# A change to a kernel

A Trainium2 kernel in raw Bass for eight cores. Each change is traced through the code before it is run; then its result is given, and at the end why.

## The inputs

From the reference program:

~~~python
kernel_name = 'mk_seq_preln_d1_jaxref_1024_330d30'
def setup_inputs(seed: int = 0):
    np.random.seed(seed)
    _w = jnp.asarray
    def _L0_attn_setup():
        import jax, jax.numpy as jnp
        import numpy as np
        KEY_DIM = 64
        key = jax.random.key(seed)
        ks = jax.random.split(key, 5)
        B, N, D, H, K, V = (2, 2048, 1024, 16, 64, 64)
        scale = 0.02
        return {'x': jax.random.normal(ks[0], (B, N, D), dtype=jnp.float32), 'query_proj': jax.random.normal(ks[1], (H, K, D), dtype=jnp.float32) * scale, 'key_proj': jax.random.normal(ks[2], (D, K), dtype=jnp.float32) * scale, 'value_proj': jax.random.normal(ks[3], (D, V), dtype=jnp.float32) * scale, 'output_proj': jax.random.normal(ks[4], (D, H, V), dtype=jnp.float32) * scale}
    _L0_attn_in = _L0_attn_setup()
    def _L0_ffn_setup():
        import jax, jax.numpy as jnp
        import numpy as np
        D_MODEL = 1024
        M = 64
        INNER = 16
        key = jax.random.key(seed)
        ks = jax.random.split(key, 9)
        def init(k, shape, fan_in):
            bound = 1.0 / np.sqrt(fan_in)
            return jax.random.uniform(k, shape, jnp.float32, -bound, bound)
        x = jax.random.normal(ks[0], (16, 4096, D_MODEL), dtype=jnp.float32)
        Win = init(ks[1], (D_MODEL, M), D_MODEL)
        bin_ = init(ks[2], (M,), D_MODEL)
        W1 = init(ks[3], (M, INNER), 1)
        b1 = init(ks[4], (M, INNER), 1)
        W2 = init(ks[5], (M, INNER), INNER)
        b2 = init(ks[6], (M,), INNER)
        Wout = init(ks[7], (M, D_MODEL), M)
        bout = init(ks[8], (D_MODEL,), M)
        return {'x': x, 'Win': Win, 'bin_': bin_, 'W1': W1, 'b1': b1, 'W2': W2, 'b2': b2, 'Wout': Wout, 'bout': bout}
    _L0_ffn_in = _L0_ffn_setup()
    _d = {
        "L0_attn_x": _L0_attn_in["x"],
        "L0_attn_query_proj": _L0_attn_in["query_proj"],
        "L0_attn_key_proj": _L0_attn_in["key_proj"],
        "L0_attn_value_proj": _L0_attn_in["value_proj"],
        "L0_attn_output_proj": _L0_attn_in["output_proj"],
        "L0_ffn_Win": _L0_ffn_in["Win"],
        "L0_ffn_bin_": _L0_ffn_in["bin_"],
        "L0_ffn_W1": _L0_ffn_in["W1"],
        "L0_ffn_b1": _L0_ffn_in["b1"],
        "L0_ffn_W2": _L0_ffn_in["W2"],
        "L0_ffn_b2": _L0_ffn_in["b2"],
        "L0_ffn_Wout": _L0_ffn_in["Wout"],
        "L0_ffn_bout": _L0_ffn_in["bout"],
    }
    _x0 = _d["L0_attn_x"]
    _d["L0_attn_x"] = jax.random.normal(jax.random.fold_in(jax.random.key(seed), 1), (4, 4096, 1024), dtype=_x0.dtype)
    del _x0
    return _d
~~~

## The kernel

This version passes the check below. Lines that stand in the diff are not repeated here, as marked.

~~~python
import contextlib
import numpy as np
import ml_dtypes
import concourse.bass as bass
import concourse.mybir as mybir
from concourse.bass_utils import run_bass_kernel_spmd
from concourse.alu_op_type import AluOpType as ALU
F32 = mybir.dt.float32
BF16 = mybir.dt.bfloat16
AF = mybir.ActivationFunctionType
D = 1024
DCH = 8
NOWN = 2048
NFULL = 4096
NHP = 8
NK = 4
NTW = 512
NTILES = 32
NSLAB = 8
# ... lines 20 to 28 stand in the diff
    SEG_AT.append(SEG_AT[-1] + _b - _a)
NG = SEG_AT[-1]
# ... lines 31 to 63 stand in the diff
    def wait_ge(self, *a, **k):
        return self
    then_inc = matmul = transpose = tensor_copy = tensor_scalar = tensor_tensor = wait_ge
    scalar_tensor_tensor = bn_stats = bn_aggr = wait_ge
def pace(pe_side, dve_side):
    at = {}
    now = [-2]
    def note(name, value):
        at[name, value] = now[0]
    def ok(need, lag):
        return all(v <= 0 or at.get((name, v), 1 << 30) <= now[0] - lag for name, v in need)
    pe, dve = pe_side(Dry(), note), dve_side(Dry(), note)
    head = {"pe": next(pe), "dve": next(dve)}
    counts = {"pe0": {}, "pe1": {}, "dve0": {}, "dve1": {}}
# ... lines 78 to 83 stand in the diff
        if g + 2 < NG:
            k, hp, a, b = SEGS[SEG_OF[g + 2]]
            mc = a + g + 2 - SEG_AT[SEG_OF[g + 2]]
# ... lines 87 to 116 stand in the diff
    x_own = nc.dram_tensor("x_own", [NOWN, D], F32, kind="ExternalInput").ap()
    x_oth = nc.dram_tensor("x_oth", [NOWN, D], F32, kind="ExternalInput").ap()
    wq_d = nc.dram_tensor("wq", [NHP, 128, DCH * 128], F32, kind="ExternalInput").ap()
    wk_d = nc.dram_tensor("wk", [128, DCH * 128], F32, kind="ExternalInput").ap()
    wv_d = nc.dram_tensor("wv", [128, DCH * 64], F32, kind="ExternalInput").ap()
    wp_d = nc.dram_tensor("wp", [128, DCH * D], F32, kind="ExternalInput").ap()
    win_d = nc.dram_tensor("win2", [128, DCH * 128], F32, kind="ExternalInput").ap()
    wout_d = nc.dram_tensor("wout2", [128, D], F32, kind="ExternalInput").ap()
    w1p_d = nc.dram_tensor("w1p", [128, 8], F32, kind="ExternalInput").ap()
    b1p_d = nc.dram_tensor("b1p", [128, 8], F32, kind="ExternalInput").ap()
    w2p_d = nc.dram_tensor("w2p", [128, 8], F32, kind="ExternalInput").ap()
    bin2_d = nc.dram_tensor("bin2", [128, 1], F32, kind="ExternalInput").ap()
    b2h_d = nc.dram_tensor("b2h", [128, 1], F32, kind="ExternalInput").ap()
# ... lines 130 to 136 stand in the diff
    def xtile(i):
        return xo_r[i] if i < OTILES else xt_r[i - OTILES]
    st = contextlib.ExitStack()
    with st:
        def sbuf(name, shape, dt):
            return st.enter_context(nc.sbuf_tensor(name, shape, dt))
        def psum(name, shape):
            return st.enter_context(nc.psum_tensor(name, shape, F32))
        def sem(name):
            return st.enter_context(nc.semaphore("sem_" + name))
        wqb = sbuf("wqb", [128, NHP, DCH, 128], BF16)
        wpb = sbuf("wpb", [128, DCH, D], BF16)
        wkb = sbuf("wkb", [128, DCH, 128], BF16)
        wvb = sbuf("wvb", [128, DCH, 64], BF16)
        winb = sbuf("winb", [128, DCH, 128], BF16)
        woutb = sbuf("woutb", [128, D], BF16)
        identb = sbuf("identb", [128, 128], BF16)
        boutbc = sbuf("boutbc_s", [128, D], F32)
        w1p = sbuf("w1p_s", [128, 8], F32)
        b1p = sbuf("b1p_s", [128, 8], F32)
        b1adj = sbuf("b1adj", [128, 8], F32)
        w2p = sbuf("w2p_s", [128, 8], F32)
        bin2 = sbuf("bin2_s", [128, 1], F32)
        b2h = sbuf("b2h_s", [128, 1], F32)
        mhalf = sbuf("mhalf", [128, 1], F32)
        lnst = sbuf("lnst", [128, 4, 12], F32)
        lnmv = sbuf("lnmv", [128, 4, 2], F32)
# ... lines 164 to 199 stand in the diff
        b1s = sem("b1adj_set")
        bns = sem("bn_stats")
        agg = sem("ln_aggr")
        nrm = sem("normed")
# ... lines 204 to 222 stand in the diff
                free = ("sev", n - 1)
                if kind in ("tr", "rt"):
                    li = a if kind == "tr" else NTILES + a
# ... lines 226 to 233 stand in the diff
                        if j == 4:
                            yield []
                        r = te.transpose(view[:, j * 128:(j + 1) * 128],
                                         r1u[:, li % 2, j * 128:(j + 1) * 128], identb[:])
                elif kind == "K":
# ... lines 239 to 245 stand in the diff
                        r = te.matmul(bank[:], wkb[:, j, :], r1t[:, slab_buf(a), j, :],
                                      start=(j == 0), stop=(j == DCH - 1))
                elif kind == "V":
# ... lines 249 to 255 stand in the diff
                        for j in range(DCH):
                            r = te.matmul(bank[:, sl * 64:(sl + 1) * 64],
                                          r1t[:, slab_buf(a), j, sl * 128:(sl + 1) * 128],
                                          wvb[:, j, :], start=(j == 0), stop=(j == DCH - 1))
                elif kind == "Q":
# ... lines 261 to 279 stand in the diff
                        r = te.matmul(bank[:], ot[:, blk % 2, c, t * 128:(t + 1) * 128],
                                      wpb[:, c, b * 512:(b + 1) * 512],
                                      start=(c == 0), stop=(c == DCH - 1))
                elif kind == "s2":
# ... lines 284 to 290 stand in the diff
                        r = te.matmul(bank[:], winb[:, j, :], r2t[:, j, :],
                                      start=(j == 0), stop=(j == DCH - 1))
                else:
                    blk, t = a // 4, a % 4
# ... lines 295 to 327 stand in the diff
            v.wait_ge(xl[q], tile_val(li))
            v.bn_stats(lnst[:, q, 0:6], xbuf[:, q, 0:512])
            v.bn_stats(lnst[:, q, 6:12], xbuf[:, q, 512:1024]).then_inc(bns, 1)
            v.wait_ge(bns, li + 1)
            v.bn_aggr(lnmv[:, q, :], lnst[:, q, :]).then_inc(agg, 1)
# ... lines 333 to 338 stand in the diff
            stats = norms = 0
            late = []
            for n, (kind, a, b) in enumerate(USES):
                if kind not in ("op", "rt", "s2", "fo"):
                    ahead = [u[1] for u in USES[n:n + 3] if u[0] == "tr"]
                    while ahead and stats <= ahead[-1]:
                        yield []
                        ln_stats(v, stats)
                        stats += 1
# ... lines 348 to 357 stand in the diff
                if kind == "tr":
                    v.tensor_copy(r1t[:, slab_buf(a // 4), :, (a % 4) * 128:(a % 4 + 1) * 128],
                                  bank[:, :].bitcast(BF16).rearrange("p (j t) -> p j t", t=128)
                                  ).then_inc(sev, 1)
# ... lines 362 to 371 stand in the diff
                        v.wait_ge(xl[t], tile_val(NTILES + a))
                    xh = xbuf[:, t, b * 512:(b + 1) * 512]
                    v.tensor_tensor(xh, xh, bank[:], op=ALU.add).then_inc(sev, 1)
                elif kind == "rt":
                    t = a % 4
                    v.tensor_copy(r2t[:, :, t * 128:(t + 1) * 128],
                                  bank[:, :].bitcast(BF16).rearrange("p (j t) -> p j t", t=128)
                                  ).then_inc(sev, 1)
                elif kind == "s2":
                    v.tensor_copy(s2sb, bank[:]).then_inc(sev, 1)
                else:
                    t = a % 4
                    v.wait_ge(bad, a + 1)
                    xh = xbuf[:, t, b * 512:(b + 1) * 512]
                    v.tensor_tensor(xh, xh, bank[:], op=ALU.add).then_inc(sev, 1)
                note("sev", n + 1)
                if late and kind != "rt":
                    li = late.pop()
                    yield [("agg", li + 1)]
                    ln_norm(v, li)
                    note("nrm", li + 1)
# ... lines 393 to 399 stand in the diff
                if kind == "rt" and late:
                    li = late.pop()
                    yield [("agg", li + 1)]
                    ln_norm(v, li)
# ... lines 404 to 419 stand in the diff
                        elif 1 < p < 7:
                            v.wait_ge(gac, 6 * a + p - 1)
                            v.tensor_tensor(gacc[p % 2], gacc[(p + 1) % 2], hh, op=ALU.add).then_inc(gac, 1)
                        elif p == 7:
                            v.wait_ge(gac, 6 * a + 6)
                            v.tensor_tensor(g2b[:], gacc[0], hh, op=ALU.add).then_inc(g2c, 1)
                    note("g2c", a + 1)
        counts = pace(pe_side, dve_side)
        def run(gen, n):
            for _ in range(n):
                next(gen, None)
        block = st.enter_context(nc.Block())
        @block.tensor
        def _(te):
# ... lines 434 to 449 stand in the diff
                    for hh in range(2):
                        mm = te.matmul(sps[g % 2][:, hh * 512:(hh + 1) * 512],
# ... lines 452 to 513 stand in the diff
        def rstd_of(e, li):
            q = li % 4
            e.wait_ge(agg, li + 1)
            e.tensor_scalar(lnve[:, q, :], lnmv[:, q, 1:2], EPS, None, op0=ALU.add).then_inc(veps, 1)
            e.wait_ge(veps, li + 1)
            e.tensor_tensor(rstd[:, q, :], lnve[:, q, :], mhalf[:], op=ALU.pow).then_inc(rsd, 1)
        def add_bout(e, t):
            e.wait_ge(nrm, NTILES + t + 1)
            e.tensor_tensor(xbuf[:, t % 4, :], xbuf[:, t % 4, :], boutbc[:], op=ALU.add).then_inc(bad, 1)
        @block.gpsimd
        def _(e):
# ... lines 525 to 533 stand in the diff
                if 1 <= i < NHP:
                    e.dma_start(wqb[:, i], wq_d[i].rearrange("p (j m) -> p j m", m=128)).then_inc(wql[i], 16)
                if i == 20:
# ... lines 537 to 543 stand in the diff
                    if t % 4:
# ... lines 545 to 596 stand in the diff
    if "nc" not in _NC_CACHE:
        _NC_CACHE["nc"] = build_nc()
    return _NC_CACHE["nc"]
def host_prep(inputs):
    f = np.float32
    x = np.asarray(inputs["L0_attn_x"], f)
    Wq = np.asarray(inputs["L0_attn_query_proj"], f)
    Wk = np.asarray(inputs["L0_attn_key_proj"], f)
    Wv = np.asarray(inputs["L0_attn_value_proj"], f)
    Wp = np.asarray(inputs["L0_attn_output_proj"], f)
    Win = np.asarray(inputs["L0_ffn_Win"], f)
    bin_ = np.asarray(inputs["L0_ffn_bin_"], f)
    W1 = np.asarray(inputs["L0_ffn_W1"], f)
    b1 = np.asarray(inputs["L0_ffn_b1"], f)
    W2 = np.asarray(inputs["L0_ffn_W2"], f)
    b2 = np.asarray(inputs["L0_ffn_b2"], f)
    Wout = np.asarray(inputs["L0_ffn_Wout"], f)
    bout = np.asarray(inputs["L0_ffn_bout"], f)
    def chunks(w):
        return np.ascontiguousarray(w.reshape(DCH, 128, -1).transpose(1, 0, 2).reshape(128, -1))
    wq = Wq.transpose(2, 0, 1).reshape(DCH, 128, NHP, 128)
    common = {
        "wq": np.ascontiguousarray(wq.transpose(2, 1, 0, 3).reshape(NHP, 128, D)),
        "wk": chunks(np.concatenate([Wk, Wk], axis=1)),
        "wv": chunks(Wv),
        "wp": chunks(Wp.transpose(1, 2, 0).reshape(D, D)),
        "win2": chunks(np.concatenate([Win, Win], axis=1)),
        "wout2": np.ascontiguousarray(np.concatenate([Wout, Wout], axis=0)),
        "w1p": np.ascontiguousarray(np.concatenate([W1[:, 0::2], W1[:, 1::2]], axis=0)),
        "b1p": np.ascontiguousarray(np.concatenate([b1[:, 0::2], b1[:, 1::2]], axis=0)),
        "w2p": np.ascontiguousarray(np.concatenate([W2[:, 0::2], W2[:, 1::2]], axis=0)),
        "bin2": np.ascontiguousarray(np.concatenate([bin_, bin_])[:, None]),
        "b2h": np.ascontiguousarray(np.concatenate([b2, np.zeros(64, f)])[:, None]),
        "boutbc": np.ascontiguousarray(np.broadcast_to(bout, (128, D))),
        "ident": np.eye(128, dtype=ml_dtypes.bfloat16),
    }
    in_maps = []
    for c in range(8):
        b, h = c // 2, c % 2
        m = dict(common)
        m["x_own"] = np.ascontiguousarray(x[b, h * NOWN:(h + 1) * NOWN])
        m["x_oth"] = np.ascontiguousarray(x[b, (1 - h) * NOWN:(2 - h) * NOWN])
        in_maps.append(m)
    return in_maps
def kernel(**inputs):
    in_maps = host_prep(inputs)
    nc = _get_nc()
    res = run_bass_kernel_spmd(nc, in_maps, core_ids=list(range(8)))
    out = np.empty((4, 4096, 1024), np.float32)
    for c in range(8):
        b, h = c // 2, c % 2
        out[b, h * NOWN:(h + 1) * NOWN] = np.asarray(res.results[c]["out"])
    return out
~~~

## The check

Each version is built for the chip and then run in the instruction-level simulator with its race detector on. The run must end, and the outputs must be finite and agree with the reference within bounds. A version can fail by a data race, a semaphore race, a deadlock, NaN or inf, wrong values, a read of memory that it has not written, or a refusal by the build. The simulator fills memory that was never written with NaN and refuses most reads of bytes that still belong to an earlier tile.

## Change 1, to the kernel above

~~~diff
--- before.py
+++ after.py
@@ -20,9 +20,9 @@
 OTILES = 16
 EPS = 1e-5
 NPT = 8
-Z_RECIP = 6
-Z_NORM = 14
-SEGS = [(0, hp, 8 * part, 8 * part + 8) for part in range(4) for hp in range(NHP)]
+SEGS = [(0, 0, 0, 4), (0, 1, 0, 4), (0, 0, 4, 8), (0, 1, 4, 8)]
+SEGS += [(0, hp, 0, 8) for hp in range(2, NHP)]
+SEGS += [(0, hp, 4 * sl, 4 * sl + 4) for sl in range(2, NSLAB) for hp in range(NHP)]
 SEGS += [(k, hp, 0, 32) for k in range(1, NK) for hp in range(NHP)]
 SEG_AT = [0]
 for _k, _hp, _a, _b in SEGS:
@@ -31,33 +31,45 @@
 SEG_OF = [s for s in range(len(SEGS)) for _ in range(SEG_AT[s + 1] - SEG_AT[s])]
 def last_part(s):
     return SEGS[s][3] == 32
-def halves_at(s, r):
-    early = {3: [0], 4: [1, 2], 5: [3], 6: [4], 7: [5, 6]}
-    if r in early:
-        return early[r]
-    return [r - 1] if 8 <= r <= SEG_AT[s + 1] - SEG_AT[s] else []
+def pv_at(s, r):
+    d = 1 if SEGS[s][0] == 0 else 2
+    if r < d:
+        return []
+    if r < 3 * d:
+        return list(range(3 * (r - d), 3 * (r - d) + 3))
+    return [2 * r, 2 * r + 1]
 def phase_a_order():
     def slab(s):
         return [("tr", i, 0) for i in range(4 * s, 4 * s + 4)] + [("K", s, 0)]
     def q(k, *chunks):
         return [("Q", k, c) for c in chunks]
-    o = slab(0) + q(0, 0) + [("V", 0, 0)] + q(0, 1, 2) + slab(1) + [("V", 1, 0)]
-    o += q(0, 3, 4) + slab(2) + [("V", 2, 0)] + q(0, 5, 6) + slab(3) + [("V", 3, 0)] + q(0, 7)
-    for s in range(4, NSLAB):
-        o += slab(s) + q(1, 2 * (s - 4)) + [("V", s, 0)] + q(1, 2 * (s - 4) + 1)
-    return o
-def output_order(b, qk):
-    q = [("Q", qk, c) for c in range(NHP)] if qk < NK else [()] * NHP
+    o = slab(0) + q(0, 0) + [("V", 0, 0)] + q(0, 1) + slab(1) + [("V", 1, 0)]
+    o += q(0, 2, 3, 4, 5, 6, 7)
+    for s in range(2, NSLAB):
+        o += slab(s) + [("V", s, 0)]
+    return o + q(1, 0) + [("ot", 0, hp) for hp in range(NHP - 1)]
+def output_order(b):
+    k = b + 1
     op = [[("op", 4 * b + t, h) for h in range(2)] for t in range(4)]
     rt = [("rt", 4 * b + t, 0) for t in range(4)]
     fo = [("fo", 4 * b + t, h) for t in range(4) for h in range(2)]
-    o = q[0:2] + op[0] + [q[2]] + op[1] + [q[3], rt[0]] + op[2] + [q[4], rt[1]] + op[3]
-    o += [q[5], rt[2], q[6], rt[3], ("s2", b, 0), q[7]] + fo
-    return [u for u in o if u]
+    part = [op[0], op[1], rt[0:1] + op[2], rt[1:2] + op[3], rt[2:4], [("s2", b, 0)], fo[0:4], fo[4:8]]
+    o = []
+    for j in range(NHP):
+        if k < NK:
+            o += [("Q", k, j + 1)] if j < NHP - 1 else [("Q", k + 1, 0)] if k + 1 < NK else []
+        if j or k == NK:
+            o += [("ot", k, j - 1)] if k < NK else [("ot", b, NHP - 1)] if j == 0 else []
+        else:
+            o += [("ot", b, NHP - 1)]
+        o += part[j]
+    return o
 USES = phase_a_order()
 for _b in range(NK):
-    USES += output_order(_b, _b + 2)
+    USES += output_order(_b)
 USE_NO = {u: n for n, u in enumerate(USES)}
+ACT_USES = [n for n, u in enumerate(USES) if u[0] == "tr" and u[1] < 4]
+N_ACT = len(ACT_USES)
 def slab_buf(s):
     return s if s < 4 else 4 if s % 2 == 0 else 0
 class Dry:
@@ -78,6 +90,7 @@
     def run(which, gen, where):
         counts[where][now[0]] = counts[where].get(now[0], 0) + 1
         head[which] = next(gen, None)
+    credit = 0
     for g in range(-2, NG + 1):
         now[0] = g
         want = []
@@ -87,30 +100,27 @@
             want.append(("sev", USE_NO["Q", k, hp] + 1))
             want.append(("sev", USE_NO["K", mc // 4, 0] + 1))
         if 0 <= g < NG:
-            k, hp, a, b = SEGS[SEG_OF[g]]
-            want.append(("sev", USE_NO["V", (a + g - SEG_AT[SEG_OF[g]]) // 4, 0] + 1))
+            s = SEG_OF[g]
+            for h in pv_at(s, g - SEG_AT[s]):
+                want.append(("sev", USE_NO["V", (SEGS[s][2] + h // 2) // 4, 0] + 1))
         for s in range(len(SEGS)):
-            if last_part(s) and g == SEG_AT[s + 1] + Z_NORM:
-                note("otm", 8 * SEGS[s][0] + SEGS[s][1] + 1)
+            if last_part(s) and g == SEG_AT[s + 1]:
+                note("onr", 8 * SEGS[s][0] + SEGS[s][1] + 1)
         while not ok(want, 0):
             if head["pe"] is not None and ok(head["pe"], 0):
                 run("pe", pe, "pe0")
             else:
-                assert ok(head["dve"], 0), (g, head)
+                assert head["dve"] is not None and ok(head["dve"], 0), (g, head)
                 run("dve", dve, "dve0")
         if g < 0 or g >= NG:
             continue
         s = SEG_OF[g]
-        r = g - SEG_AT[s]
-        n = 3 - len(halves_at(s, r)) * 2 if r > 0 else 1
-        if s >= 32 and r % 3 == 0:
-            n = min(n, 0)
-        for _ in range(n):
+        halves = len(pv_at(s, g - SEG_AT[s]))
+        for _ in range({0: 2, 2: 1, 3: 0}[halves]):
             if head["pe"] is not None and ok(head["pe"], 1):
                 run("pe", pe, "pe1")
-        for _ in range(0 if r < 2 else 1):
-            if head["dve"] is not None and ok(head["dve"], 1):
-                run("dve", dve, "dve1")
+        if g + 1 != SEG_AT[s + 1] and head["dve"] is not None and ok(head["dve"], 1):
+            run("dve", dve, "dve1")
     return counts
 def build_nc():
     nc = bass.Bass("TRN2", target_bir_lowering=False)
@@ -130,7 +140,6 @@
     bout_d = nc.dram_tensor("boutbc", [128, D], F32, kind="ExternalInput").ap()
     ident_d = nc.dram_tensor("ident", [128, 128], BF16, kind="ExternalInput").ap()
     out_d = nc.dram_tensor("out", [NOWN, D], F32, kind="ExternalOutput").ap()
-    rz_d = nc.dram_tensor("rz", [NK * NHP, 2 * NTW], F32, kind="Internal").ap()
     xo_r = x_own.rearrange("(t p) d -> t p d", p=128)
     xt_r = x_oth.rearrange("(t p) d -> t p d", p=128)
     out_r = out_d.rearrange("(t p) d -> t p d", p=128)
@@ -164,36 +173,36 @@
         lnve = sbuf("lnve", [128, 4, 1], F32)
         rstd = sbuf("rstd", [128, 4, 1], F32)
         k2t = sbuf("k2t", [128, NFULL], BF16)
-        vab = sbuf("vab", [128, 32, 129], BF16)
+        vab = sbuf("vab", [128, 32, 65], BF16)
         r1t = sbuf("r1t", [128, 5, DCH, NTW], BF16)
         qt = sbuf("qt", [128, 2, NHP, NTW], BF16)
         ot = sbuf("ot", [128, 2, NHP, NTW], BF16)
         ptu = sbuf("ptu", [128, NPT, 1024], BF16)
         xbuf = sbuf("xbuf", [128, 4, D], F32)
         r1u = sbuf("r1u", [128, 2, D], BF16)
-        oun = sbuf("oun", [128, 8, 2, NTW], F32)
-        zrow = sbuf("zrow", [128, 2, 8], F32)
-        zrec = sbuf("zrec", [128, 2, 8], F32)
-        rcpb = sbuf("rcpb", [128, 2, NTW], F32)
+        oacc = sbuf("oacc", [128, NHP, 2, 260], F32)
+        zrec = sbuf("zrec", [128, 2, 2, 4, 1], F32)
+        on = sbuf("on", [128, 2, 4, 128], BF16)
         g2b = sbuf("g2b", [128, NTW], BF16)
+        s2sb = sbuf("s2sb", [128, NTW], F32)[:, :]
+        hz = [sbuf(f"hz{q}", [128, NTW], F32)[:, :] for q in range(2)]
+        hr = [sbuf(f"hr{q}", [128, NTW], F32)[:, :] for q in range(2)]
+        gacc = [sbuf(f"gacc{q}", [128, NTW], F32)[:, :] for q in range(2)]
+        warm = sbuf("warm", [128, 1], F32)
         r2t = r1t[:, 4]
-        s2sb = oun[:, 2, 0, :]
-        hz = [oun[:, 2, 1, :], oun[:, 3, 0, :]]
-        hr = [oun[:, 3, 1, :], oun[:, 4, 0, :]]
-        gacc = [oun[:, 4, 1, :], oun[:, 5, 0, :]]
         sps = [psum("spa", [128, 1024]), psum("spb", [128, 1024])]
-        obk = [psum("oA", [128, NTW]), psum("oB", [128, NTW])]
+        obk = psum("ob", [128, 1024])
         side = [psum("sda", [128, NTW]), psum("sdb", [128, NTW])]
+        osum = obk[:, :].rearrange("p (h x) -> p h x", h=2)[:, :, 0:260]
         idl = sem("ident_load")
         small = sem("small_loads")
         xl = [sem(f"xload{q}") for q in range(4)]
         wkl, wvl, wpl, winl, woutl = (sem(n + "_load") for n in ("wk", "wv", "wp", "win", "wout"))
         wql = [sem(f"wq_load{c}") for c in range(NHP)]
-        zgat = [sem(f"z_gathered{q}") for q in range(2)]
-        zwr = [sem(f"recip_written{q}") for q in range(2)]
-        zbc = [sem(f"recip_broadcast{q}") for q in range(2)]
+        boutl = sem("bout_load")
         ost = [sem(f"ostore{q}") for q in range(4)]
         pset = sem("pool_set")
+        wset = sem("warm_set")
         veps = sem("var_eps")
         rsd = sem("rstd_set")
         bad = sem("bout_added")
@@ -204,19 +213,24 @@
         sev = sem("side_evac")
         oev = sem("o_evac")
         rcp = sem("z_recip")
-        otm = sem("o_normed")
+        onr = sem("o_normed")
         ffn = sem("ffn_op")
         gac = sem("g_accum")
         g2c = sem("g2_cast")
         ex = sem("exped")
         smm = sem("s_mm")
         smd = sem("side_mm")
-        pvh = sem("pv_first_half")
+        sea = sem("side_evac_act")
         pvd = sem("pv_mm")
         def tile_val(li):
             return 16 * (li // 4 + 1)
-        def z_val(n):
-            return n // 2 + 1
+        def wait_ev(e, n):
+            if n in ACT_USES:
+                e.wait_ge(sea, ACT_USES.index(n) + 1)
+            elif n >= 0:
+                e.wait_ge(sev, ev_val(n))
+        def ev_val(n):
+            return n + 1 - sum(1 for u in ACT_USES if u <= n)
         def pe_side(te, note):
             for n, (kind, a, b) in enumerate(USES):
                 bank = side[n % 2]
@@ -226,8 +240,7 @@
                     yield [free, ("nrm", li + 1)]
                     if n == 0:
                         te.wait_ge(idl, 16)
-                    if n >= 2:
-                        te.wait_ge(sev, n - 1)
+                    wait_ev(te, n - 2)
                     te.wait_ge(nrm, li + 1)
                     view = bank[:, :].bitcast(BF16)
                     for j in range(DCH):
@@ -239,7 +252,7 @@
                     yield [("sev", n)]
                     if a == 0:
                         te.wait_ge(wkl, 16)
-                    te.wait_ge(sev, n)
+                    wait_ev(te, n - 1)
                     for j in range(DCH):
                         if j:
                             yield []
@@ -249,7 +262,7 @@
                     yield [free]
                     if a == 0:
                         te.wait_ge(wvl, 16)
-                    te.wait_ge(sev, n - 1)
+                    wait_ev(te, n - 2)
                     for sl in range(4):
                         if sl:
                             yield []
@@ -261,19 +274,27 @@
                     yield [free]
                     if a == 0:
                         te.wait_ge(wql[b], 16)
-                    te.wait_ge(sev, n - 1)
+                    wait_ev(te, n - 2)
                     for j in range(DCH):
                         if j:
                             yield []
                         r = te.matmul(bank[:], wqb[:, b, j, :], r1t[:, a, j, :],
                                       start=(j == 0), stop=(j == DCH - 1))
+                elif kind == "ot":
+                    yield [free, ("onr", 8 * a + b + 1)]
+                    wait_ev(te, n - 2)
+                    te.wait_ge(onr, 8 * a + b + 1)
+                    view = bank[:, :].bitcast(BF16)
+                    for c in range(4):
+                        r = te.transpose(view[:, c * 128:(c + 1) * 128], on[:, b % 2, c, :], identb[:])
                 elif kind == "op":
                     blk, t = a // 4, a % 4
-                    yield [free, ("otm", 8 * (blk + 1))]
+                    done = USE_NO["ot", blk, NHP - 1]
+                    yield [free, ("sev", done + 1)]
                     if a == 0 and b == 0:
                         te.wait_ge(wpl, 16)
-                    te.wait_ge(sev, n - 1)
-                    te.wait_ge(otm, 8 * (blk + 1))
+                    wait_ev(te, n - 2)
+                    wait_ev(te, done)
                     for c in range(DCH):
                         if c:
                             yield []
@@ -284,7 +305,7 @@
                     yield [("sev", n)]
                     if a == 0:
                         te.wait_ge(winl, 16)
-                    te.wait_ge(sev, n)
+                    wait_ev(te, n - 1)
                     for j in range(DCH):
                         if j:
                             yield []
@@ -295,33 +316,25 @@
                     yield [free, ("g2c", blk + 1)]
                     if a == 0 and b == 0:
                         te.wait_ge(woutl, 16)
-                    te.wait_ge(sev, n - 1)
+                    wait_ev(te, n - 2)
                     te.wait_ge(g2c, blk + 1)
                     r = te.matmul(bank[:], g2b[:, t * 128:(t + 1) * 128],
                                   woutb[:, b * 512:(b + 1) * 512], start=True, stop=True)
                 r.then_inc(smd, 1)
                 note("smd", n + 1)
+                if n in ACT_USES:
+                    note("sev", n + 1)
         def pv_half(te, s, h):
             k, hp, a, b = SEGS[s]
-            p = h // 2
-            swap = (h + p) % 2
             n = SEG_AT[s + 1] - SEG_AT[s]
-            if h % 2:
-                te.wait_ge(pvh, SEG_AT[s] // 2 + p + 1)
-            for g in (SEG_AT[s] + 2 * p, SEG_AT[s] + 2 * p + 1):
-                mc = a + g - SEG_AT[s]
-                for rg in range(2):
-                    hd = rg ^ swap
-                    rows = slice(64 * rg, 64 * rg + 64)
-                    lhs = vab[rows, mc, 64:129] if hd == 0 else vab[rows, mc, 0:128]
-                    o = obk[0][0:65, :] if hd == 0 else obk[1][:]
-                    r = te.matmul(o, lhs, ptu[rows, g % NPT, hd * 512:(hd + 1) * 512],
-                                  start=(h == 0 and g == SEG_AT[s]),
-                                  stop=(h == n - 1 and g == SEG_AT[s] + n - 1),
-                                  skip_group_check=True)
-            if h % 2 == 0:
-                r.then_inc(pvh, 1)
-            elif h == n - 1:
+            i, hd = h // 2, h % 2
+            g = SEG_AT[s] + i
+            for c in range(4):
+                r = te.matmul(osum[:, hd, c * 65:(c + 1) * 65],
+                              ptu[:, g % NPT, hd * 512 + c * 128:hd * 512 + (c + 1) * 128],
+                              vab[:, a + i, :], start=(i == 0 and c == 0), stop=(i == n - 1),
+                              skip_group_check=True)
+            if h == 2 * n - 1:
                 r.then_inc(pvd, 1)
         def ln_stats(v, li):
             q = li % 4
@@ -333,6 +346,9 @@
         def ln_norm(v, li):
             q = li % 4
             v.wait_ge(rsd, li + 1)
+            before = USE_NO.get(("tr", li - 2, 0))
+            if before in ACT_USES:
+                v.wait_ge(smd, before + 1)
             v.tensor_scalar(r1u[:, li % 2, :], xbuf[:, q, :], lnmv[:, q, 0:1], rstd[:, q, :],
                             op0=ALU.subtract, op1=ALU.mult).then_inc(nrm, 1)
         def dve_side(v, note):
@@ -348,10 +364,13 @@
                         note("agg", stats)
                     ahead = [u[1] for u in USES[n:n + 2] if u[0] == "tr"]
                     while ahead and norms <= ahead[-1]:
-                        yield [("agg", norms + 1)]
+                        before = USE_NO.get(("tr", norms - 2, 0), -1)
+                        yield [("agg", norms + 1), ("smd", before + 1)]
                         ln_norm(v, norms)
                         norms += 1
                         note("nrm", norms)
+                if n in ACT_USES:
+                    continue
                 bank = side[n % 2]
                 yield [("smd", n + 1)]
                 v.wait_ge(smd, n + 1)
@@ -362,10 +381,12 @@
                 elif kind == "K":
                     v.tensor_copy(k2t[:, a * 512:(a + 1) * 512], bank[:]).then_inc(sev, 1)
                 elif kind == "V":
-                    v.tensor_copy(vab[:, 4 * a:4 * a + 4, 64:128],
+                    v.tensor_copy(vab[:, 4 * a:4 * a + 4, 0:64],
                                   bank[:, 0:256].rearrange("p (m d) -> p m d", d=64)).then_inc(sev, 1)
                 elif kind == "Q":
                     v.tensor_copy(qt[:, a % 2, b, :], bank[:]).then_inc(sev, 1)
+                elif kind == "ot":
+                    v.tensor_copy(ot[:, a % 2, b, :], bank[:, :].bitcast(BF16)[:, 0:512]).then_inc(sev, 1)
                 elif kind == "op":
                     t = a % 4
                     if b == 0:
@@ -393,7 +414,7 @@
                 if kind == "op" and b == 1:
                     li = NTILES + a
                     yield []
-                    v.wait_ge(sev, n + 1)
+                    v.wait_ge(sev, ev_val(n))
                     ln_stats(v, li)
                     note("agg", li + 1)
                     late.append(li)
@@ -404,16 +425,19 @@
                     note("nrm", li + 1)
                 if kind == "s2":
                     f = 16 * a
-                    v.wait_ge(sev, n + 1)
+                    v.wait_ge(sev, ev_val(n))
                     for p in range(8):
                         yield []
                         z, hh = hz[p % 2], hr[p % 2]
                         v.tensor_scalar(z, s2sb, w1p[:, p:p + 1], b1adj[:, p:p + 1],
                                         op0=ALU.mult, op1=ALU.add).then_inc(ffn, 1)
+                        yield []
                         v.wait_ge(ffn, f + 2 * p + 1)
                         v.tensor_scalar(hh, z, 0.0, w2p[:, p:p + 1], op0=ALU.max,
                                         op1=ALU.mult).then_inc(ffn, 1)
-                        v.wait_ge(ffn, f + 2 * p + 2)
+                        if p:
+                            yield []
+                            v.wait_ge(ffn, f + 2 * p + 2)
                         if p == 1:
                             v.scalar_tensor_tensor(gacc[1], hr[0], b2h[:], hh, op0=ALU.add,
                                                    op1=ALU.add).then_inc(gac, 1)
@@ -434,16 +458,16 @@
             gen = pe_side(te, lambda *a: None)
             next(gen)
             te.wait_ge(pset, 1)
-            for g in range(-2, NG + 1):
+            for g in range(-2, NG):
                 run(gen, counts["pe0"].get(g, 0))
                 if g + 2 < NG:
                     s = SEG_OF[g + 2]
                     k, hp, a, b = SEGS[s]
                     r = g + 2 - SEG_AT[s]
                     if r == 0:
-                        te.wait_ge(sev, USE_NO["Q", k, hp] + 1)
+                        wait_ev(te, USE_NO["Q", k, hp])
                     if k == 0 and hp == 0 and (a + r) % 4 == 0:
-                        te.wait_ge(sev, USE_NO["K", (a + r) // 4, 0] + 1)
+                        wait_ev(te, USE_NO["K", (a + r) // 4, 0])
                     if g >= 0:
                         te.wait_ge(ex, g + 1)
                     mc = a + r
@@ -452,62 +476,66 @@
                                        k2t[hh * 64:hh * 64 + 64, mc * 128:(mc + 1) * 128],
                                        qt[hh * 64:hh * 64 + 64, k % 2, hp, :], start=True, stop=True)
                     mm.then_inc(smm, 1)
-                elif g >= 0:
-                    te.wait_ge(ex, min(g + 1, NG))
-                for s in sorted({SEG_OF[max(g - 1, 0)], SEG_OF[min(max(g, 0), NG - 1)]}):
-                    for h in halves_at(s, g - SEG_AT[s]):
-                        k, hp, a, b = SEGS[s]
+                else:
+                    te.wait_ge(ex, g + 1)
+                if g >= 0:
+                    s = SEG_OF[g]
+                    k, hp, a, b = SEGS[s]
+                    for h in pv_at(s, g - SEG_AT[s]):
                         if h == 0 and s > 0:
-                            te.wait_ge(oev, s)
-                        if k == 0 and hp == 0 and h % 4 == 0:
-                            te.wait_ge(sev, USE_NO["V", (a + h) // 4, 0] + 1)
+                            before = SEGS[s - 1]
+                            if before[0] == 0:
+                                te.wait_ge(oev, s)
+                            else:
+                                te.wait_ge(onr, 8 * before[0] + before[1] + 1)
+                        if k == 0 and hp == 0 and h % 8 == 0:
+                            wait_ev(te, USE_NO["V", (a + h // 2) // 4, 0])
                         pv_half(te, s, h)
                 run(gen, counts["pe1"].get(g, 0))
             run(gen, 1 << 20)
         def o_out(v, s):
             k, hp, a, b = SEGS[s]
-            q = hp if k == 0 else hp % 2
             v.wait_ge(pvd, s + 1)
-            if a == 0:
-                v.tensor_copy(oun[0:65, q, 0, :], obk[0][0:65, :])
-                v.tensor_copy(oun[:, q, 1, :], obk[1][:]).then_inc(oev, 1)
-            else:
-                v.tensor_tensor(oun[0:65, q, 0, :], oun[0:65, q, 0, :], obk[0][0:65, :], op=ALU.add)
-                v.tensor_tensor(oun[:, q, 1, :], oun[:, q, 1, :], obk[1][:], op=ALU.add).then_inc(oev, 1)
-        def z_recip(v, s):
-            k, hp, a, b = SEGS[s]
-            n = 8 * k + hp
-            v.wait_ge(zgat[n % 2], 32 * z_val(n))
-            v.reciprocal(zrec[:, n % 2, :], zrow[:, n % 2, :]).then_inc(rcp, 1)
-        def o_norm(v, s):
-            k, hp, a, b = SEGS[s]
-            n = 8 * k + hp
-            q = hp if k == 0 else hp % 2
-            v.wait_ge(zbc[n % 2], 32 * z_val(n))
-            v.tensor_tensor(ot[0:64, k % 2, hp, :], oun[0:64, q, 0, :], rcpb[0:64, n % 2, :], op=ALU.mult)
-            v.tensor_tensor(ot[64:128, k % 2, hp, :], oun[64:128, q, 1, :], rcpb[64:128, n % 2, :],
-                            op=ALU.mult).then_inc(otm, 1)
+            if k == 0:
+                if a == 0:
+                    v.tensor_copy(oacc[:, hp], osum).then_inc(oev, 1)
+                else:
+                    v.tensor_tensor(oacc[:, hp], oacc[:, hp], osum, op=ALU.add).then_inc(oev, 1)
+            if last_part(s):
+                n = 8 * k + hp
+                src = oacc[:, hp] if k == 0 else osum
+                src = src.rearrange("p h (c e) -> p h c e", e=65)
+                if k == 0:
+                    v.wait_ge(oev, s + 1)
+                v.reciprocal(zrec[:, n % 2], src[:, :, :, 64:65]).then_inc(rcp, 1)
+                v.wait_ge(rcp, n + 1)
+                r = v.tensor_tensor(on[:, n % 2].rearrange("p c (h e) -> p h c e", h=2),
+                                    src[:, :, :, 0:64], zrec[:, n % 2].to_broadcast([128, 2, 4, 64]),
+                                    op=ALU.mult)
+                r.then_inc(onr, 1)
         @block.vector
         def _(v):
-            v.wait_ge(small, 16 * 6)
-            v.scalar_tensor_tensor(b1adj[:], w1p[:], bin2[:], b1p[:], op0=ALU.mult, op1=ALU.add)
             gen = dve_side(v, lambda *a: None)
             next(gen)
             for g in range(-2, NG + 1):
                 run(gen, counts["dve0"].get(g, 0))
-                for s in range(len(SEGS)):
-                    if g == SEG_AT[s + 1]:
-                        o_out(v, s)
-                    if last_part(s) and g == SEG_AT[s + 1] + Z_RECIP:
-                        z_recip(v, s)
-                    if last_part(s) and g == SEG_AT[s + 1] + Z_NORM:
-                        o_norm(v, s)
+                if g > 0 and g in SEG_AT:
+                    o_out(v, SEG_AT.index(g) - 1)
+                if g == 0:
+                    v.wait_ge(small, 16 * 5)
+                    v.scalar_tensor_tensor(b1adj[:], w1p[:], bin2[:], b1p[:], op0=ALU.mult, op1=ALU.add)
                 run(gen, counts["dve1"].get(g, 0))
-            z_recip(v, len(SEGS) - 1)
-            o_norm(v, len(SEGS) - 1)
             run(gen, 1 << 20)
         @block.scalar
         def _(sc):
+            sc.wait_ge(wset, 1)
+            sc.activation(warm[:], warm[:], AF.Exp)
+            for n in ACT_USES:
+                i = USES[n][1]
+                sc.wait_ge(smd, n + 1)
+                sc.activation(r1t[:, 0, :, i * 128:(i + 1) * 128],
+                              side[n % 2][:, :].bitcast(BF16).rearrange("p (j t) -> p j t", t=128),
+                              AF.Copy).then_inc(sea, 1)
             for g in range(NG):
                 sc.wait_ge(smm, g + 1)
                 sc.activation(ptu[:, g % NPT, :], sps[g % 2][:], AF.Exp, scale=0.125).then_inc(ex, 1)
@@ -525,9 +553,9 @@
             e.dma_start(wkb[:], wk_d.rearrange("p (j m) -> p j m", m=128)).then_inc(wkl, 16)
             e.dma_start(wqb[:, 0], wq_d[0].rearrange("p (j m) -> p j m", m=128)).then_inc(wql[0], 16)
             e.dma_start(wvb[:], wv_d.rearrange("p (j m) -> p j m", m=64)).then_inc(wvl, 16)
+            e.memset(warm[:], 0.0).then_inc(wset, 1)
             e.memset(mhalf[:], -0.5)
-            e.memset(vab[:, :, 0:64], 1.0)
-            e.memset(vab[:, :, 128:129], 1.0).then_inc(pset, 1)
+            e.memset(vab[:, :, 64:65], 1.0).then_inc(pset, 1)
             e.wait_ge(pset, 1)
             for i in range(NTILES):
                 rstd_of(e, i)
@@ -537,7 +565,7 @@
                     e.dma_start(winb[:], win_d.rearrange("p (j m) -> p j m", m=128)).then_inc(winl, 16)
                     e.dma_start(woutb[:], wout_d).then_inc(woutl, 16)
                     e.dma_start(wpb[:], wp_d.rearrange("p (c d) -> p c d", d=D)).then_inc(wpl, 16)
-            e.wait_ge(small, 16 * 6)
+            e.wait_ge(boutl, 16)
             for blk in range(NK):
                 for t in range(4 * blk, 4 * blk + 4):
                     rstd_of(e, NTILES + t)
@@ -545,52 +573,33 @@
                         add_bout(e, t - 1)
                 add_bout(e, 4 * blk + 3)
                 for t in range(4 * blk, 4 * blk + 4):
-                    e.wait_ge(sev, USE_NO["fo", t, 1] + 1)
+                    wait_ev(e, USE_NO["fo", t, 1])
                     e.dma_start(out_r[t], xbuf[:, t % 4, :]).then_inc(ost[t % 4], 16)
             for q in range(4):
                 e.wait_ge(ost[q], 16 * NK)
-        def z_chain(e, s):
-            k, hp, a, b = SEGS[s]
-            n = 8 * k + hp
-            q = hp if k == 0 else hp % 2
-            e.wait_ge(oev, s + 1)
-            e.dma_start(zrow[:, n % 2, 0:4], oun[64:65, q, 0, :].rearrange("o (p f) -> o p f", f=4)
-                        ).then_inc(zgat[n % 2], 16)
-            e.dma_start(zrow[:, n % 2, 4:8], oun[0:1, q, 1, :].rearrange("o (p f) -> o p f", f=4)
-                        ).then_inc(zgat[n % 2], 16)
-            e.wait_ge(rcp, n + 1)
-            e.dma_start(rz_d[n].rearrange("(h p f) -> p h f", h=2, f=4),
-                        zrec[:, n % 2, :].rearrange("p (h f) -> p h f", h=2)).then_inc(zwr[n % 2], 16)
-            e.wait_ge(zwr[n % 2], 16 * z_val(n))
-            for h in range(2):
-                e.dma_start(rcpb[64 * h:64 * h + 64, n % 2, :],
-                            rz_d[n, h * NTW:(h + 1) * NTW].unsqueeze(0).to_broadcast([64, NTW])
-                            ).then_inc(zbc[n % 2], 16)
         @block.sync
         def _(e):
             e.dma_start(identb[:], ident_d).then_inc(idl, 16)
             for i in range(4):
                 e.dma_start(xbuf[:, i, :], xtile(i)).then_inc(xl[i], 16)
-            e.dma_start(w1p[:], w1p_d).then_inc(small, 16)
-            e.dma_start(b1p[:], b1p_d).then_inc(small, 16)
-            e.dma_start(w2p[:], w2p_d).then_inc(small, 16)
-            e.dma_start(bin2[:], bin2_d).then_inc(small, 16)
-            e.dma_start(b2h[:], b2h_d).then_inc(small, 16)
-            e.dma_start(boutbc[:], bout_d).then_inc(small, 16)
             for i in range(4, NTILES):
                 e.wait_ge(nrm, i - 3)
                 e.dma_start(xbuf[:, i % 4, :], xtile(i)).then_inc(xl[i % 4], 16)
+                if i == 8:
+                    e.dma_start(w1p[:], w1p_d).then_inc(small, 16)
+                    e.dma_start(b1p[:], b1p_d).then_inc(small, 16)
+                    e.dma_start(w2p[:], w2p_d).then_inc(small, 16)
+                    e.dma_start(bin2[:], bin2_d).then_inc(small, 16)
+                    e.dma_start(b2h[:], b2h_d).then_inc(small, 16)
+                if i == 24:
+                    e.dma_start(boutbc[:], bout_d).then_inc(boutl, 16)
             for t in range(4):
                 e.wait_ge(nrm, NTILES - 3 + t)
                 e.dma_start(xbuf[:, t, :], xo_r[t]).then_inc(xl[t], 16)
-            for s in range(len(SEGS)):
-                if last_part(s):
-                    k, hp = SEGS[s][0:2]
-                    if k > 0 and hp == NHP - 1:
-                        for t in range(4):
-                            e.wait_ge(ost[t], 16 * k)
-                            e.dma_start(xbuf[:, t, :], xo_r[4 * k + t]).then_inc(xl[t], 16)
-                    z_chain(e, s)
+            for k in range(1, NK):
+                for t in range(4):
+                    e.wait_ge(ost[t], 16 * k)
+                    e.dma_start(xbuf[:, t, :], xo_r[4 * k + t]).then_inc(xl[t], 16)
     return nc
 _NC_CACHE = {}
 def _get_nc():
~~~

### Trace

1. The hunks in order.
- Constants: `SEGS` is recut. Block 0 now has 4 + 6 + 48 = 58 segments (256 groups); k=1..3 keep 32-group segments.
- `pv_at` is new; `phase_a_order` and `output_order` are rewritten. They add "ot" uses and `ACT_USES`.
- `pace`: new wants, an `onr` note, new step budgets.
- Buffers: `rz_d`, `oun`, `zrow` and `rcpb` go. `vab` becomes [128,32,65]. `oacc`, `on`, `zrec`, `s2sb`, `hz`, `hr`, `gacc` and `warm` are new, and `ob` is one two-bank PSUM tensor.
- Semaphores: `sea`, `onr`, `wset` and `boutl` arrive. The z semaphores, `otm` and `pvh` go.
- `pe_side`: waits go through `wait_ev`, and an ot transpose is added.
- `pv_half`: the queries are stationary and V streams.
- `ln_norm` gets an `smd` wait. `dve_side` skips `ACT_USES`, and the FFN gets more yields.
- PE main loop: `oev`/`onr` waits. `o_out` now normalises as well.
- Vector block: the `b1adj` op moves to g == 0 behind `small` 80. The scalar block evacuates four transposes.
- gpsimd: memsets for `warm` and column 64 of `vab`. sync: the small loads move inside the loop at i == 8, bout at i == 24.

2. Counting of side evacuations. `USES` begins tr0..tr3 (n=0..3), K0 (4), Q(0,0) (5), V0 (6), Q(0,1) (7), tr4 (8). `ACT_USES` = [0,1,2,3]. `ev_val(4)` = 5-4 = 1, the first DVE increment; `ev_val(5)` = 2. PE at n=2 waits `sea`>=1, and at K0 `sea`>=4. The counts agree with the increments.

3. Space. PSUM: `sps` 4 banks, `ob` 2, `side` 2, together 8. SBUF bytes per partition: weights and ident 40192, boutbc 4096, small tensors about 600, k2t 8192, vab 4160, r1t 40960, qt+ot+ptu+xbuf 65536, r1u 4096, oacc 16640, zrec/on/g2b 2112, FFN scratch 14336. The sum is about 200920, against roughly 212992 usable. It fits by about 12 KB.

4. PV accumulation. Does `start=(i == 0 and c == 0)` damage neighbours in the bank? `osum` puts hd 0 in bank 0 and hd 1 in bank 1. The Trainium skill's PSUM page says a first matmul clears the bits of the whole bank over the quadrants written; c=1..3 at i=0 then find clear bits and overwrite, and later i accumulate. All 128 output partitions are written. Columns 0..259 are complete before `pvd`. Correct.

5. Normalisation operands. `zrec` [128,2,4,1] broadcasts to [128,2,4,64]; `src[:, :, :, 0:64]` has three free dimensions, and there is at most one PSUM input. `onr` reaches n+1 in segment order, and `oev` reaches 58 after block 0. PE for s=58 waits `oev` 58, then `onr` 9 for s=59. These match.

6. Reuse of `on[:, n % 2]`. `o_out` for n+2 waits only for `pvd`, so PE must issue ot(n) before the last PV of n+2. For k>=1, the forced Q(k,j+2), at two groups before that segment's start, comes after ot(k,j-1) in `USES` and so forces it. For ot(0,0..5) no Q follows soon enough: Q(1,0) stands in front of them, and the last-slab segments are four groups long. PE budgets there are 2,0,0,1. If K7 and V7 were only forced at g=222 and 225, the eight Q(1,0) steps would end at g=236, after `pvd` for n=2 is issued at g=235. Whether the side work runs ahead needs the full pace count, so this remains a possible race late in block 0.

7. Now the moved `b1adj`. Vector queue at g == 0, after dve0 of g = -2, -1, 0 and before dve1:
`v.wait_ge(small, 16 * 5)`.
The producers are on sync:
`for i in range(4, NTILES): e.wait_ge(nrm, i - 3)` with the five loads under `if i == 8`.
So `small` starts to rise only after `nrm` >= 5, which is the norm of tile 4. Only the vector engine increments `nrm`. Has the vector queue issued that norm before g == 0?

8. Run `pace` by hand. At g=-2 the wants are sev 6 (Q(0,0)) and sev 5 (K0). DVE steps run only while these are unmet and PE cannot move. `dve_side` at n=0 looks at `USES[0:2]` and norms tiles 0 and 1; n=1 norms tile 2; n=2 norms tile 3; n=3 looks at tr3 and K0, nothing new. Each of these n then hits `continue`.

n=4 looks at K0 and Q, with no norm, and evacuates K0, noting sev 5. n=5 looks at Q and V0, with no norm. PE meanwhile finishes Q(0,0), runs V0 (free needs sev 5) and stops at Q(0,1), which needs sev 6. The DVE step then evacuates Q(0,0) and notes sev 6. The generator moves to n=6, where `USES[6:9]` holds tr4, and it stops at the `yield []` before `ln_stats(v, 4)`. The wants are met.

Norms issued: 4. Tile 4's norm comes only at n=7, where `USES[7:9]` contains tr4.

9. Could g=-1 or g=0 force more? At g=-1 the wants are again Q(0,0) and K0 (mc=1). At g=0, mc=2 asks for K0 again, and `pv_at(0, 0)` returns [] since r < d = 1, so V0 is not wanted. dve0 is 0 for both. pe1/dve1 are skipped for g<0 by `continue`, and dve1 at g=0 stands after the `small` wait. The vector queue thus reaches that wait with exactly four `nrm` increments before it.

10. Sync side with `nrm`=4: i=4 (1), 5 (2), 6 (3) and 7 (4) pass; i=8 waits for 5. The w1p, b1p, w2p, bin2 and b2h loads are behind it in program order. gpsimd issues no load on `small`. The cycle: vector waits `small` 80, sync waits `nrm` 5, and `nrm` 5 is later in the vector queue. In the old text these loads preceded the loop, with no such dependence.

11. Remaining places. `b2h` and `boutbc` have completion waits. FFN p=0 drops a wait, but p=1 waits ffn f+4 before reading `hr[0]`. The `warm` memset is ordered by `wset`. Nothing here fails earlier than g=0.

12. Weighing. The possible `on` overwrite would be late in block 0 and depends on pacing. The cycle over `small` and `nrm` arises on every schedule, before the first PV evacuation, and no timing opens it. The forecast is a hang.

Verdict before the run: it deadlocks (chance of passing: 3 in 100).

### Result

The version deadlocked.

~~~text
DeadlockException: Deadlock detected!
simulate(): machine quiescent with 5 timeline(s) still parked — deadlock:
  Core 0: DVE waits for SP, SP waits for DVE.
  Core 0: DVE is stuck at I-13286 (EventSemaphore, just before kernel.py:526): sem_small_loads (Sem101) is 0 and must be >= 80. SP I-16823 (DMACopy, kernel.py:589) would add 16, but comes 2 instructions after I-16821, where SP is stuck; 4 more instructions would add to it.
  Core 0: SP is stuck at I-16821 (EventSemaphore, just before kernel.py:587): sem_normed (Sem132) is 4 and must be >= 5. DVE I-13302 (TensorScalarPtr, kernel.py:352) would add 1, but comes 16 instructions after I-13286, where DVE is stuck; 43 more instructions would add to it.
  Core 0: ACT is stuck at I-14486 (EventSemaphore, just before kernel.py:541): sem_s_mm (Sem141) is 4 and must be >= 5. PE I-188 (Matmult, kernel.py:475) would add 1, but comes 26 instructions after I-162, where PE is stuck; 1019 more instructions would add to it.
  Core 0: PE is stuck at I-162 (EventSemaphore, just before kernel.py:333): sem_side_evac (Sem133) is 2 and must be >= 3. DVE I-13294 (TensorCopy, kernel.py:384) would add 1, but comes 8 instructions after I-13286, where DVE is stuck; 189 more instructions would add to it.
  Core 0: PL is stuck at I-16554 (EventSemaphore, just before kernel.py:545): sem_ln_aggr (Sem131) is 4 and must be >= 5. DVE I-13292 (BNStatsAggregate, kernel.py:345) would add 1, but comes 6 instructions after I-13286, where DVE is stuck; 43 more instructions would add to it.
~~~

## Trying a fix

Steps 7 to 10 found this: DVE's wait for sem_small_loads (0 of 80) stands before the fifth norm, and SP's wait for sem_normed (4 of 5) stands before those loads. The wait must come after that norm; moving it leaves the loads where the change put them.

~~~diff
--- before.py
+++ after.py
@@ -522,5 +522,5 @@
                 if g > 0 and g in SEG_AT:
                     o_out(v, SEG_AT.index(g) - 1)
-                if g == 0:
+                if g == 8:
                     v.wait_ge(small, 16 * 5)
                     v.scalar_tensor_tensor(b1adj[:], w1p[:], bin2[:], b1p[:], op0=ALU.mult, op1=ALU.add)
~~~

At g=6 `pace` demands K1, whose transposes need the norms of tiles 4 to 7. Eight norms therefore precede the wait at g=8, while the loads need five. The first reader of `b1adj`, the FFN of block 0, comes after group 256. No count or space changes. Step 6's overwrite of `on` remains the risk: recounted, V7 is issued by g=220 and ot(0,0) at g=232, before the last PV at g=235, so the margin is narrow but sufficient. Chance of passing: 86 in 100.

The patched version passed the check.

The run confirms the cure and shows no race on `on` in the simulator; the patched version was not run on a chip. No semaphore order is added and the loads stay under `if i == 8`. "The wait must come after that norm" claims too much: loads issued at any of i=4 to i=7 need at most four norms and would also break the cycle. Nothing of the change is given up.

## Why change 1 failed

An engine executes its own queue in order, so a wait must not depend on an increment that stands later in that queue, even through another engine. Before the change the small loads stood ahead of sync's loop and needed no norm, so a wait at the head of the vector block was harmless. A chip would hang too (not run): the overview page gives each engine its own instruction stream, synchronised through semaphores.

The trace in hindsight. The forecast was right, by the right cause: steps 7 to 10 decided it.

Step 1 calls `zrec`, `s2sb`, `hz`, `hr` and `gacc` new. `zrec` is only reshaped, from `[128, 2, 8]`, and the other four were views of `oun` that now have storage of their own.

Step 3 is false in one figure: "zrec/on/g2b 2112". These are 64 + 2048 + 1024 = 3136 bytes, so the sum is about 201944 and about 11 KB is left, not "about 12 KB". The fit still holds.

Step 6 left open an overwrite of `on` from a partial pace count. Its premise for "would end at g=236" does not hold: counted in full, `pace` issues V7 by g=220, before either K7 or V7 is demanded, so Q(1,0) ends at g=232, with ot(0,0) behind it in the same group. Its rule for k>=1 has no Q behind ot(3,5); there too the order rests on the pace count. The patched version has the same lines and pacing there, and the race detector reported nothing; that run settles nothing about the chip.

To carry over. When loads are moved behind a wait in one engine's queue, find every consumer's wait on their semaphore and check the increments that the loads now need: those from the consumer's own queue must stand before that wait, counted at the exact place where it stands, and those from another engine must not depend on anything behind it.
